# A change to a kernel

A Trainium2 kernel in Tile for eight cores. Each change is traced through the code before it is run; then its result is given, and at the end why.

## The inputs

From the reference program:

~~~python
kernel_name = 'mk_seq_postln_d1_jaxref_r4_88f30e'
~~~

The reference program's inputs, by name, type and shape, before any split over the cores:

~~~text
L0_attn_x: bfloat16 [16, 512, 256]
L0_attn_qkv_w: bfloat16 [768, 256]
L0_attn_proj_w: bfloat16 [256, 256]
L0_attn_proj_b: bfloat16 [256]
L0_attn_slopes: bfloat16 [16]
L0_ffn_routing_W: bfloat16 [8, 256]
L0_ffn_expert_bias: bfloat16 [8]
L0_ffn_sW1: bfloat16 [256, 128]
L0_ffn_sb1: bfloat16 [128]
L0_ffn_sW2: bfloat16 [128, 256]
L0_ffn_sb2: bfloat16 [256]
L0_ffn_rW1: bfloat16 [8, 256, 128]
L0_ffn_rb1: bfloat16 [8, 128]
L0_ffn_rW2: bfloat16 [8, 128, 256]
L0_ffn_rb2: bfloat16 [8, 256]
~~~

## The kernel

This version passes the check below. Lines that stand in the diff are not repeated here, as marked.

~~~python
# ... lines 1 to 10 stand in the diff
EXP_SET = "natural_log_exp_and_others"
# ... lines 12 to 59 stand in the diff
    nc = tc.nc
    x_in = ins["L0_attn_x"]
    out = outs[0]
    consts = [nc.inline_tensor(a, name=f"const{i}") for i, a in enumerate(_constants())]
    groups = [list(range(8))]
    with (
        tc.tile_pool(name="const", bufs=1) as cp,
        tc.tile_pool(name="big", bufs=1) as bp,
        tc.tile_pool(name="work", bufs=2) as wp,
# ... lines 69 to 83 stand in the diff
        wn = bp.tile([128, 6, 256], BF, name="wn")
        wv = ins["L0_attn_qkv_w"][:, :].rearrange("(t p) c -> p t c", p=128)
# ... lines 86 to 104 stand in the diff
        pbb = bp.tile([128, 256], BF, name="pbb")
        nc.sync.dma_start(out=pbb[:], in_=ins["L0_attn_proj_b"][:].unsqueeze(0).to_broadcast([128, 256]))
        rwn = cp.tile([8, 256], BF, name="rwn")
        nc.sync.dma_start(out=rwn[:], in_=ins["L0_ffn_routing_W"][:, :])
        ebb = cp.tile([128, 8], BF, name="ebb")
        nc.sync.dma_start(out=ebb[:], in_=ins["L0_ffn_expert_bias"][:].unsqueeze(0).to_broadcast([128, 8]))
        w1 = bp.tile([128, 9, 2, 128], BF, name="w1")
        for e in range(8):
            nc.sync.dma_start(out=w1[:, e, :, :], in_=ins["L0_ffn_rW1"][e, :, :].rearrange("(t p) h -> p t h", p=128))
        nc.sync.dma_start(out=w1[:, 8, :, :], in_=ins["L0_ffn_sW1"][:, :].rearrange("(t p) h -> p t h", p=128))
        w2 = bp.tile([128, 9, 256], BF, name="w2")
        nc.sync.dma_start(out=w2[:, 0:8, :], in_=ins["L0_ffn_rW2"][:, :, :].rearrange("e h d -> h e d"))
        nc.sync.dma_start(out=w2[:, 8, :], in_=ins["L0_ffn_sW2"][:, :])
        ind = cp.tile([8, 8, 256], BF, name="ind")
        nc.sync.dma_start(out=ind[:], in_=consts[4][:, :].rearrange("e (a n) -> e a n", a=8))
        b1n = cp.tile([9, 128], BF, name="b1n")
        nc.sync.dma_start(out=b1n[0:8, :], in_=ins["L0_ffn_rb1"][:, :])
        nc.sync.dma_start(out=b1n[8:9, :], in_=ins["L0_ffn_sb1"][:].unsqueeze(0))
        b2 = cp.tile([9, 256], BF, name="b2")
        nc.sync.dma_start(out=b2[0:8, :], in_=ins["L0_ffn_rb2"][:, :])
# ... lines 125 to 137 stand in the diff
        nc.vector.scalar_tensor_tensor(sv[:], slb[:], 32.0, amask, op0=ALU.mult, op1=ALU.mult)
# ... lines 139 to 220 stand in the diff
                qg[:, b, GROUP_OF[h], lo:hi],
                sv[:, h : h + 1],
# ... lines 223 to 237 stand in the diff
                tok = pair * 2 + i
                for cc in range(2):
                    nc.tensor.matmul(
                        t[:, i, :],
                        lhsT=xT[:, b, cc, tok * 128 : tok * 128 + 128],
                        rhs=vpT[:, 0, cc, :],
                        start=cc == 0,
                        stop=cc == 1,
                    )
            nc.vector.tensor_copy(
# ... lines 248 to 305 stand in the diff
                nc.tensor.transpose(t[:, cc * 8 : cc * 8 + 8], cchunk(rwn[:], cc), ident[0:8, 0:8])
# ... lines 307 to 321 stand in the diff
            q0 = b * 512 + j0 * 128
            W = w * 128
            s = ps_s.tile([128, 2 // w, 4, W], F32, name="s")
            for i in range(2 // w):
                h = h0 + i
                g = GROUP_OF[h]
                for kb in range(4):
                    def mm(biased, c0, c1):
                        nc.tensor.matmul(
                            s[:, i, kb, c0:c1],
                            lhsT=kt[:, biased, b, g, kb * 128 : kb * 128 + 128],
                            rhs=qm[:, h, q0 + c0 : q0 + c1],
                            start=True,
                            stop=True,
                        )
                    if kb < j0:
                        mm(1, 0, W)
                    elif kb == j0:
                        mm(0, 0, 128)
                        if w == 2:
                            mm(1, 128, 256)
                    else:
                        mm(0, 0, W)
            p = pp.tile([128, 1408], BF, name="p")
            nc.scalar.activation(p[:, 0:1024], s[:].rearrange("p i k q -> p (i k q)"), ACT.Exp, scale=0.25)
            if w == 2:
                d = p[:, j0 * 256 : j0 * 256 + 768].rearrange("p (a n) -> p a n", a=2)[:, :, 0:128]
                nc.gpsimd.tensor_mul(d, d, edec[:, h0, :].unsqueeze(1).to_broadcast([128, 2, 128]))
            else:
                d = p[:, j0 * 128 : j0 * 128 + 1024].rearrange("p (a n) -> p a n", a=2)[:, :, 0:128]
                nc.gpsimd.tensor_mul(d, d, edec[:, h0 : h0 + 2, :])
            p_tiles[n] = p
        def pv(n):
            u, h0 = tiles[n]
            b, j0, w = units[u]
            W = w * 128
# ... lines 358 to 366 stand in the diff
                        c = (i * 4 + kb) * W + jq * 128
                        nc.tensor.matmul(
                            o[:, jq, hi, :],
                            lhsT=p[:, c : c + 128],
                            rhs=vt[:, b * 4 + kb, h, :],
# ... lines 372 to 387 stand in the diff
            mv = wp.tile([128, w, 2], F32, name="mv" + tag)
            for t in range(w):
                stats = wp.tile([128, 6], F32, name="bst" + tag)
                nc.vector.bn_stats(stats[:], y[:, t, :])
                nc.vector.bn_aggr(mv[:, t, :], stats[:])
            return mv
        def layernorm_rstd(mv, w, tag):
            rstd = wp.tile([128, w], F32, name="rstd" + tag)
            nc.scalar.activation(rstd[:], mv[:, :, 1], ACT.Ln, bias=eps[:])
            nc.scalar.activation(rstd[:], rstd[:], ACT.Exp, scale=-0.5)
            return rstd
        def layernorm_apply(dst, y, mv, rstd, w):
            for t in range(w):
# ... lines 401 to 411 stand in the diff
                for t in range(w):
                    nc.tensor.transpose(ot[:, cc, t * 128 : t * 128 + 128], cchunk(osb[:, t, :], cc), ident)
# ... lines 414 to 420 stand in the diff
                        y[:, t, :],
                        lhsT=osT[:, cc, t * 128 : t * 128 + 128],
                        rhs=vpT[:, 1, cc, :],
                        start=cc == 0,
                        stop=cc == 1,
                    )
            ya = wp.tile([128, w, 256], F32, name="ya")
            nc.vector.tensor_add(ya[:], y[:], xb[:, t0 : t0 + w, :])
            mv = layernorm_stats(ya, w, "a")
            yield W * 4
            rstd = layernorm_rstd(mv, w, "a")
            x1 = wp.tile([128, w, 256], BF, name="x1")
            layernorm_apply(x1, ya, mv, rstd, w)
            yield 0
            xt = ps_h.tile([128, 2, W], BF, name="h")
            for cc in range(2):
                for t in range(w):
                    nc.tensor.transpose(xt[:, cc, t * 128 : t * 128 + 128], cchunk(x1[:, t, :], cc), ident)
            x1T = wp.tile([128, 2, W], BF, name="x1T")
            nc.vector.tensor_copy(x1T[:], xt[:])
            yield W * 2
            lg_ps = ps_h.tile([128, w, 8], F32, name="h")
            for t in range(w):
                for cc in range(2):
                    nc.tensor.matmul(
                        lg_ps[:, t, :],
                        lhsT=x1T[:, cc, t * 128 : t * 128 + 128],
                        rhs=rwT[:, cc, :],
                        start=cc == 0,
                        stop=cc == 1,
                    )
            lg = wp.tile([128, w, 8], F32, name="lg")
            nc.vector.tensor_add(lg[:], lg_ps[:], ebb[:].unsqueeze(1).to_broadcast([128, w, 8]))
            ab = wp.tile([128, w, 8], F32, name="ab")
            nc.vector.scalar_tensor_tensor(ab[:], lg[:], -1.0, lg[:], op0=ALU.mult, op1=ALU.min)
            yield 100
            sp = wp.tile([128, w, 8], F32, name="sp")
            nc.scalar.activation(sp[:], ab[:], ACT.Exp)
            nc.scalar.activation(sp[:], sp[:], ACT.Ln, bias=1.0)
            nc.vector.scalar_tensor_tensor(sp[:], lg[:], 0.0, sp[:], op0=ALU.max, op1=ALU.add)
            yield 0
            av = wp.tile([128, w, 8], F32, name="av")
            nc.scalar.activation(av[:], sp[:], ACT.Ln)
            nc.scalar.activation(av[:], av[:], ACT.Exp, scale=0.5)
            cw = wp.tile([128, w, 8], BF, name="cw")
            for t in range(w):
                mx = wp.tile([128, 8], F32, name="mx")
                nc.vector.max(mx[:], lg[:, t, :])
                nc.vector.scalar_tensor_tensor(
                    cw[:, t, :], lg[:, t, :], mx[:, 1:2], av[:, t, :], op0=ALU.is_ge, op1=ALU.mult
                )
            yield 0
            E = 1024 // W
            hs = wp.tile([128, 9, W], BF, name="hs")
            g = wp.tile([128, 8, W], BF, name="g")
            cwb = wp.tile([128, 8, W], BF, name="cwb")
            wide = {}
            def hidden(part):
                wide[part] = t = ps_s.tile([128, E, W], F32, name="s")
                per = E // 2
                for bank in range(2):
                    e0 = part * E + bank * per
                    nc.tensor.matmul(
                        t[:, bank * per : bank * per + per, :],
                        lhsT=b1n[0:8, :],
                        rhs=ind[:, e0 : e0 + per, 0:W],
                        start=True,
                        stop=False,
                    )
                    for i in range(per):
                        for cc in range(2):
                            nc.tensor.matmul(
                                t[:, bank * per + i, :],
                                lhsT=w1[:, e0 + i, cc, :],
                                rhs=x1T[:, cc, :],
                                start=False,
                                stop=i == per - 1 and cc == 1,
                            )
            def hidden_shared():
                wide["s"] = t = ps_h.tile([128, W], F32, name="h")
                for cc in range(2):
                    nc.tensor.matmul(t[:], lhsT=w1[:, 8, cc, :], rhs=x1T[:, cc, :], start=cc == 0, stop=cc == 1)
            def silu(part):
                nc.scalar.activation(
                    hs[:, part * E : part * E + E, :].rearrange("p e n -> p (e n)"),
                    wide[part][:].rearrange("p e n -> p (e n)"),
                    ACT.Silu,
                )
            def weigh(part, weights):
                nc.vector.tensor_mul(g[:, part * E : part * E + E, :], hs[:, part * E : part * E + E, :], weights)
            def second(e):
                for t in range(w):
                    nc.tensor.matmul(
                        y[:, t, :],
                        lhsT=(g[:, e, :] if e < 8 else hs[:, 8, :])[:, t * 128 : t * 128 + 128],
                        rhs=w2[:, e, :],
                        start=False,
                        stop=e == 7 and t == w - 1,
                    )
            parts = range(8 // E)
            if tail:
                for part in parts:
                    hidden(part)
                hidden_shared()
            ct_ps = ps_h.tile([8, W], BF, name="h")
            for t in range(w):
                nc.tensor.transpose(ct_ps[:, t * 128 : t * 128 + 128], cw[:, t, :], ident)
            cT = wp.tile([9, W], BF, name="cT")
            nc.vector.memset(cT[:], 1.0)
            nc.vector.tensor_copy(cT[0:8, :], ct_ps[:])
            if not tail:
                cd = dp.tile([8, W], BF, name=f"cd{u}")
                nc.sync.dma_start(out=cd[:], in_=cT[0:8, :])
                nc.sync.dma_start(
                    out=cwb[:].rearrange("p e n -> p (e n)"),
                    in_=cd[:].flatten().unsqueeze(0).to_broadcast([128, 8 * W]),
                )
                yield W
                for part in parts:
                    hidden(part)
                hidden_shared()
            nc.scalar.preload_act_table_set(SILU_SET)
            for part in parts:
                silu(part)
# ... lines 545 to 551 stand in the diff
                    y[:, t, :], lhsT=cT[:, t * 128 : t * 128 + 128], rhs=b2[:], start=False, stop=False
                )
            yield W * 4
            if tail:
                for part in parts:
                    t = ps_s.tile([128, E, W], F32, name="s")
                    for e in range(E):
                        for k in range(w):
                            nc.tensor.matmul(
                                t[:, e, k * 128 : k * 128 + 128],
                                lhsT=cw[:, k, part * E + e : part * E + e + 1].to_broadcast([128, 128]),
                                rhs=ident,
                                start=True,
                                stop=True,
                            )
                    weigh(part, t[:])
            else:
                for part in parts:
                    weigh(part, cwb[:, part * E : part * E + E, :])
                yield 0
            step = 3 if w == 1 else 2
            for i, e in enumerate([8, 0, 1, 2, 3, 4, 5, 6, 7]):
                second(e)
                if i % step == step - 1:
                    yield step * w * 256
            mv = layernorm_stats(y, w, "b")
            yield 0
# ... lines 579 to 584 stand in the diff
                inc = cc.remote_dma_broadcast_einops(
                    every[:],
                    res[:].rearrange("p t c -> p (t c)"),
                    remote_sem=recv,
                    repeat="R p f -> S p R f",
                )
                cc.wait_inc(recv, inc, acquire=[every[:]])
            for t in range(w):
                ov = out[:, :, :].rearrange("(r b) (j p) c -> b j p r c", b=2, p=128)[b, j0 + t]
                nc.sync.dma_start(out=ov, in_=every[:, :, t * 256 : t * 256 + 256])
            yield 0
# ... lines 596 to 629 stand in the diff
~~~

## The check

Each version is built for the chip and then run in the instruction-level simulator with its race detector on. The run must end, and the outputs must be finite and agree with the reference within bounds. A version can fail by a data race, a semaphore race, a deadlock, NaN or inf, wrong values, a read of memory that it has not written, or a refusal by the build. The simulator fills memory that was never written with NaN and refuses most reads of bytes that still belong to an earlier tile. Tile gives a tile its slot at its first write; tiles of one tag take their slots in the order in which the code first writes them, while other ready work may be reordered; a deadlock over slots is found when the kernel is built. The race detector takes semaphore waits and drains, with what follows from them, as order. Queue order serves between TensorE's matmuls and transposes, except in the row-tile case below; on another engine it does not order a compute instruction's write after an earlier compute instruction's read, whatever the distance. It also counts as data races, when nothing orders them, two engines on one PSUM bank and 32-partition quadrant, reads included; two matmuls from different row tiles of one tiling mode into one bank and quadrant; and two Pool instructions in which different Q7 cores both read or both write the same 16 partitions, the cores being counted from each operand's start partition. A wait on an engine's compute instruction covers its earlier compute instructions. Most reads of SBUF or PSUM bytes last written under another tensor's name are refused, padding included.

## Change 1, to the kernel above

~~~diff
--- before.py
+++ after.py
@@ -1,10 +1,10 @@
-import math
 import ml_dtypes
 import numpy as np
 from concourse import bass, mybir
 from concourse.bass import MemoryType
 BF = mybir.dt.bfloat16
 F32 = mybir.dt.float32
+U32 = mybir.dt.uint32
 ACT = mybir.ActivationFunctionType
 ALU = mybir.AluOpType
 AX = mybir.AxisListType
@@ -12,48 +12,44 @@
 SILU_SET = "silu_and_others"
 GROUPS = [(0, 6), (6, 5), (11, 5)]
 GROUP_OF = [g for g, (_, n) in enumerate(GROUPS) for _ in range(n)]
-KR = 96
+HALF = 64
+KR = 112
 def input_shard_spec():
     return {"L0_attn_x": (("core_a", "core_b", "hbm"), None, None)}
 def _constants():
     bf = ml_dtypes.bfloat16
     ident = np.eye(128, dtype=np.float32)
-    perm = np.zeros((128, 128), np.float32)
-    for j in range(128):
-        base, d = j // 16 * 16, j % 16
-        perm[base + (d + 8) % 16, j] = 1.0
     inv = (1.0 / 10000.0 ** (np.arange(0, 16, 2, dtype=np.float32) / np.float32(16))).astype(np.float32)
     ang = (np.arange(512, dtype=np.float32)[:, None] * inv[None, :]).astype(np.float32)
-    sin = np.tile(np.sin(ang), (1, 2)).T
-    cos = np.tile(np.cos(ang), (1, 2)).T
-    sgn = np.where(np.arange(16) < 8, -1.0, 1.0)[:, None]
-    cost = np.tile(cos, (8, 1))
-    sint = np.tile(sin * sgn, (8, 1))
+    sin = np.tile(np.sin(ang).T, (8, 1))
+    cos = np.tile(np.cos(ang).T, (16, 1))
+    sin = np.concatenate([sin, -sin], axis=0)
     dist = np.minimum(np.arange(128)[:, None] - np.arange(128)[None, :], 0).astype(np.float32)
     hmask = np.zeros((128, 16), np.float32)
     amask = np.zeros((128, 16), np.float32)
     amask[KR : KR + 11] = 1.0
     for g0, n in GROUPS:
         for i in range(n):
-            hmask[i * 16 : i * 16 + 16, g0 + i] = 1.0
+            for half in (0, HALF):
+                hmask[half + i * 8 : half + i * 8 + 8, g0 + i] = 1.0
     k = np.arange(512)
-    krow = np.zeros((32, 512), np.float32)
+    krow = np.zeros((16, 512), np.float32)
     krow[0] = k % 128
     krow[1] = k // 128 * 128
     krow[2:11] = 1.0
-    qrow = np.zeros((32, 512), np.float32)
+    qrow = np.zeros((16, 512), np.float32)
     qrow[0:2] = 1.0
     for i in range(9):
         qrow[2 + i] = -(2.0**i) * (k >> i & 1)
+    ind = np.zeros((8, 8, 256), np.float32)
+    for e in range(8):
+        ind[e, e, :] = 1.0
     pack = lambda *a: np.ascontiguousarray(np.concatenate(a, axis=1).astype(bf))
-    ind = np.zeros((8, 4, 2, 256), np.float32)
-    for e in range(8):
-        ind[e, e // 2, e % 2, :] = 1.0
     return (
-        pack(ident, perm),
-        pack(cost, sint),
+        pack(ident),
+        pack(cos, sin),
         pack(dist, hmask, amask),
-        pack(krow, qrow),
+        pack(np.zeros_like(krow), krow, qrow),
         pack(ind.reshape(8, 2048)),
     )
 def kernel(tc, ins, outs):
@@ -69,15 +65,15 @@
         tc.tile_pool(name="dram", bufs=1, space=MemoryType.DRAM) as dp,
         tc.tile_pool(name="ppool", bufs=5) as pp,
         tc.tile_pool(name="ps", bufs=2, space=MemoryType.PSUM) as ps_s,
-        tc.tile_pool(name="po", bufs=1, space=MemoryType.PSUM) as ps_o,
         tc.tile_pool(name="ph", bufs=2, space=MemoryType.PSUM) as ps_h,
         tc.tile_pool(name="py", bufs=1, space=MemoryType.PSUM) as ps_y,
+        tc.tile_pool(name="po", bufs=2, space=MemoryType.PSUM) as ps_o,
         nc.allow_low_precision(reason="bf16 activations"),
         tc.manual_schedule(engines={mybir.EngineType.PE, mybir.EngineType.Activation}),
     ):
-        idp = cp.tile([128, 256], BF, name="idp")
-        nc.sync.dma_start(out=idp[:], in_=consts[0][:, :])
-        ident, perm = idp[:, 0:128], idp[:, 128:256]
+        ident_t = cp.tile([128, 128], BF, name="ident")
+        ident = ident_t[:]
+        nc.sync.dma_start(out=ident, in_=consts[0][:, :])
         xs = bp.tile([128, 8, 256], BF, name="xs")
         xv = x_in[:, :, :].flatten_outer_dims().rearrange("(t p) c -> p t c", p=128)
         nc.scalar.dma_start(out=xs[:, 0:4, :], in_=xv[:, 0:4, :])
@@ -86,19 +82,24 @@
         nc.sync.dma_start(out=wn[:, 0:4:2, :], in_=wv[:, 0:4:2, :])
         cst = cp.tile([128, 2, 512], BF, name="cst")
         nc.sync.dma_start(out=cst[:], in_=consts[1][:, :].rearrange("p (t n) -> p t n", t=2))
-        nc.scalar.dma_start(out=wn[:, 4:6, :], in_=wv[:, 4:6, :])
         dm = cp.tile([128, 160], BF, name="dm")
-        nc.sync.dma_start(out=dm[:], in_=consts[2][:, :])
+        nc.scalar.dma_start(out=dm[:], in_=consts[2][:, :])
         dist, hmask, amask = dm[:, 0:128], dm[:, 128:144], dm[:, 144:160]
         slb = cp.tile([128, 16], BF, name="slb")
         nc.scalar.dma_start(out=slb[:], in_=ins["L0_attn_slopes"][:].unsqueeze(0).to_broadcast([128, 16]))
-        nc.sync.dma_start(out=wn[:, 1:4:2, :], in_=wv[:, 1:4:2, :])
         kt = bp.tile([128, 2, 2, 3, 512], BF, name="kt")
         qg = bp.tile([128, 2, 3, 512], BF, name="qg")
-        kq = consts[3][:, :].rearrange("r (t n) -> r t n", t=2)
-        for b in range(2):
-            nc.gpsimd.dma_start(out=kt[KR:128, 1, b, :, :], in_=kq[:, 0:1, :].to_broadcast([32, 3, 512]))
-            nc.gpsimd.dma_start(out=qg[KR:128, b, :, :], in_=kq[:, 1:2, :].to_broadcast([32, 3, 512]))
+        kq = consts[3][:, :].rearrange("r (t n) -> r t n", t=3)
+        for v in range(2):
+            nc.gpsimd.dma_start(
+                out=kt[KR:128, v, :, :, :].rearrange("p b g n -> p (b g) n"),
+                in_=kq[:, v : v + 1, :].to_broadcast([16, 6, 512]),
+            )
+        nc.gpsimd.dma_start(
+            out=qg[KR:128, :, :, :].rearrange("p b g n -> p (b g) n"), in_=kq[:, 2:3, :].to_broadcast([16, 6, 512])
+        )
+        nc.scalar.dma_start(out=wn[:, 4:6, :], in_=wv[:, 4:6, :])
+        nc.sync.dma_start(out=wn[:, 1:4:2, :], in_=wv[:, 1:4:2, :])
         nc.sync.dma_start(out=xs[:, 4:8, :], in_=xv[:, 4:8, :])
         pwn = bp.tile([128, 2, 256], BF, name="pwn")
         nc.sync.dma_start(out=pwn[:], in_=ins["L0_attn_proj_w"][:, :].rearrange("(t p) c -> p t c", p=128))
@@ -125,13 +126,10 @@
         nc.sync.dma_start(out=b2[8:9, :], in_=ins["L0_ffn_sb2"][:].unsqueeze(0))
         nc.scalar.preload_act_table_set(EXP_SET)
         qm = bp.tile([128, 16, 1024], BF, name="qm")
-        U32 = mybir.dt.uint32
         warm = cp.tile([128, 512], BF, name="warm")
         nc.vector.memset(warm[:], 0.0)
-        for b in range(2):
-            nc.gpsimd.memset(kt[KR:128, 0, b, :, :].bitcast(U32), 0)
-            nc.gpsimd.memset(kt[64:KR, :, b, 1:3, :].bitcast(U32), 0)
-            nc.gpsimd.memset(qg[64:KR, b, 1:3, :].bitcast(U32), 0)
+        wg = bp.tile([128, 2, 2, 3, 128], BF, name="wg")
+        nc.vector.memset(wg[:].rearrange("p a c g n -> p (a c g n)").bitcast(U32), 0)
         sl8 = cp.tile([128, 16], F32, name="sl8")
         nc.vector.tensor_scalar(sl8[:], slb[:], 8.0, None, op0=ALU.mult)
         sv = cp.tile([128, 16], F32, name="sv")
@@ -139,82 +137,81 @@
         nc.vector.tensor_add(sv[:], sv[:], hmask)
         edec = bp.tile([128, 16, 128], BF, name="edec")
         vt = bp.tile([128, 8, 16, 17], BF, name="vt")
-        nc.vector.memset(vt[:, :, :, 16:17], 1.0)
-        wT = bp.tile([128, 2, 4, 256], BF, name="wT")
+        nc.gpsimd.memset(vt[:, :, :, 16:17], 1.0)
         xT = bp.tile([128, 2, 2, 512], BF, name="xT")
         vpT = bp.tile([128, 2, 2, 256], BF, name="vpT")
         wps = ps_h.tile([128, 512], F32, name="h")
         for i in range(9):
             nc.tensor.matmul(wps[:], lhsT=warm[:, 0:128], rhs=warm[:], start=True, stop=True)
-        def xpose8(dst, srcs, engine, pool=None, name="s"):
-            t = (pool or ps_s).tile([128, 1024], BF, name=name)
-            for i, (src, idm) in enumerate(srcs):
-                nc.tensor.transpose(t[:, i * 128 : (i + 1) * 128], src, idm)
-            for i, d in enumerate(dst):
-                e = engine if engine != "both" else ("act" if i % 2 == 0 else "dve")
-                w = 1024 // len(dst)
-                src = t[:, i * w : (i + 1) * w]
-                if len(d.shape) == 3:
-                    src = src.rearrange("p (a n) -> p a n", a=d.shape[1])
-                if e == "act":
-                    nc.scalar.copy(d, src)
-                else:
-                    nc.vector.tensor_copy(d, src)
         def cchunk(t, cc):
             return t[:, cc * 128 : (cc + 1) * 128]
-        def w_pose(half, engine, **kw):
-            srcs = []
+        def copy(engine, dst, src):
+            if engine == "act":
+                nc.scalar.copy(dst, src)
+            elif engine == "pool":
+                nc.gpsimd.tensor_copy(dst, src)
+            else:
+                nc.vector.tensor_copy(dst, src)
+        def w_rows(g, t, heads, first, engines):
+            g0, n = GROUPS[g]
+            lo, hi = heads
+            for which in range(2):
+                src = t[:, which, :, (lo - first) * 16 : (hi - first) * 16].rearrange(
+                    "p c (h a d) -> p c h a d", a=2, d=8
+                )
+                for half in range(2):
+                    dst = wg[:, which, :, g, half * HALF + (lo - g0) * 8 : half * HALF + (hi - g0) * 8]
+                    copy(engines[which], dst.rearrange("p c (h d) -> p c h d", d=8), src[:, :, :, half, :])
+        def w_pose(half, pool, name):
+            t = pool.tile([128, 2, 2, 128], BF, name=name)
+            for which in range(2):
+                for cc in range(2):
+                    nc.tensor.transpose(t[:, which, cc, :], cchunk(wn[:, which * 2 + half, :], cc), ident)
+            return t
+        def x_pose(b, engines, pool, name):
+            t = pool.tile([128, 2, 512], BF, name=name)
             for cc in range(2):
-                for t in (half, 2 + half):
-                    for idm in (ident, perm):
-                        srcs.append((cchunk(wn[:, t, :], cc), idm))
-            xpose8([wT[:, cc, :, half * 128 : half * 128 + 128] for cc in range(2)], srcs, engine, **kw)
-        def x_pose(b, engine, **kw):
-            srcs = [(cchunk(xs[:, b * 4 + t, :], cc), ident) for cc in range(2) for t in range(4)]
-            xpose8([xT[:, b, cc, :] for cc in range(2)], srcs, engine, **kw)
-        def vp_pose(engine, **kw):
-            srcs = []
-            for w, base in ((wn, 4), (pwn, 0)):
-                for cc in range(2):
-                    for t in range(2):
-                        srcs.append((cchunk(w[:, base + t, :], cc), ident))
-            xpose8([vpT[:, a, :, :].rearrange("p c n -> p (c n)") for a in range(2)], srcs, engine, **kw)
-        x_pose(0, "both")
-        w_pose(0, "both")
-        def rope(b, g, which, pool, lo=0, hi=512):
-            g0, n = GROUPS[g]
-            R = n * 16
+                for i in range(4):
+                    nc.tensor.transpose(t[:, cc, i * 128 : i * 128 + 128], cchunk(xs[:, b * 4 + i, :], cc), ident)
+            for cc in range(2):
+                copy(engines[cc], xT[:, b, cc, :], t[:, cc, :])
+        def vp_pose(a):
+            src, base = ((wn, 4), (pwn, 0))[a]
+            t = ps_h.tile([128, 2, 256], BF, name="h")
+            for cc in range(2):
+                for i in range(2):
+                    nc.tensor.transpose(t[:, cc, i * 128 : i * 128 + 128], cchunk(src[:, base + i, :], cc), ident)
+            nc.vector.tensor_copy(vpT[:, a, :, :], t[:])
+        x_pose(0, ("act", "dve"), ps_s, "s")
+        w0 = w_pose(0, ps_s, "s")
+        w_rows(0, w0, (0, 6), 0, ("dve", "act"))
+        def rope(b, g, which, pool, lo=0, hi=512, early=False):
             w = hi - lo
+            t = (ps_s if early else ps_h).tile([128, 512], F32, name="s" if early else "h")
+            for cc in range(2):
+                nc.tensor.matmul(
+                    t[:, 0:w],
+                    lhsT=wg[:, which, cc, g, :],
+                    rhs=xT[:, b, cc, lo:hi],
+                    start=cc == 0,
+                    stop=cc == 1,
+                )
+            src = t
+            if early:
+                src = wp.tile([128, 512], BF, name="ropein")
+                nc.scalar.copy(src[:, 0:w], t[:, 0:w])
+            yield 1024
             tmp = wp.tile([128, 2, 512], BF, name="ropetmp")
-            parts = None
-            if pool == "s":
-                t = ps_s.tile([128, 2, 512], F32, name="s")
-                parts = [t[0:R, r, 0:w] for r in range(2)]
-            for r in range(2):
-                dst = parts[r] if parts else ps_h.tile([128, 512], F32, name="h")[0:R, 0:w]
-                for cc in range(2):
-                    nc.tensor.matmul(
-                        dst,
-                        lhsT=wT[:, cc, which * 2 + r, g0 * 16 : g0 * 16 + R],
-                        rhs=xT[:, b, cc, lo:hi],
-                        start=cc == 0,
-                        stop=cc == 1,
-                    )
-                if not parts:
-                    nc.vector.tensor_mul(tmp[0:R, r, 0:w], dst, cst[0:R, r, lo:hi])
-                    yield
-            if parts:
-                nc.vector.tensor_mul(tmp[0:R, :, 0:w], t[0:R, :, 0:w], cst[0:R, :, lo:hi])
-            a0, a1 = tmp[0:R, 0, 0:w], tmp[0:R, 1, 0:w]
+            nc.vector.tensor_mul(tmp[0:HALF, 1, 0:w], src[HALF:128, 0:w], cst[HALF:128, 1, lo:hi])
+            nc.vector.tensor_mul(tmp[HALF:128, 1, 0:w], src[0:HALF, 0:w], cst[0:HALF, 1, lo:hi])
+            nc.vector.tensor_mul(tmp[:, 0, 0:w], src[:, 0:w], cst[:, 0, lo:hi])
+            a0, a1 = tmp[0:KR, 0, 0:w], tmp[0:KR, 1, 0:w]
             if which == 1:
-                nc.vector.tensor_add(kt[0:R, 0, b, g, lo:hi], a0, a1)
-                if parts:
-                    nc.vector.tensor_add(kt[0:R, 1, b, g, lo:hi], a0, a1)
-                else:
-                    nc.gpsimd.tensor_copy(kt[0:R, 1, b, g, lo:hi], kt[0:R, 0, b, g, lo:hi])
+                nc.vector.tensor_add(kt[0:KR, 0, b, g, lo:hi], a0, a1)
+                copy("act" if early else "pool", kt[0:KR, 1, b, g, lo:hi], kt[0:KR, 0, b, g, lo:hi])
             else:
-                nc.vector.tensor_add(qg[0:R, b, g, lo:hi], a0, a1)
-            yield
+                nc.vector.tensor_add(qg[0:KR, b, g, lo:hi], a0, a1)
+            yield 0
         def qmask(b, h, lo=0, hi=512):
             nc.vector.tensor_scalar(
                 qm[:, h, b * 512 + lo : b * 512 + hi],
@@ -223,15 +220,19 @@
                 None,
                 op0=ALU.mult,
             )
-        def group(b, g, pool="h"):
-            yield from rope(b, g, 1, pool)
-            yield from rope(b, g, 0, pool)
+        def decay(h):
+            nc.scalar.activation(edec[:, h, :], dist, ACT.Exp, scale=sl8[:, h : h + 1])
+        def group(b, g):
+            yield from rope(b, g, 1, ps_h)
+            yield from rope(b, g, 0, ps_h)
             g0, n = GROUPS[g]
             for h in range(g0, g0 + n):
                 qmask(b, h)
-                if (h - g0) % 2:
-                    yield
-            yield
+                if b == 0:
+                    decay(h)
+                yield 0
+            done.add((b, 0, g))
+            done.add((b, 2, g))
         def vproj(b, pair):
             t = ps_h.tile([128, 2, 256], F32, name="h")
             for i in range(2):
@@ -248,58 +249,18 @@
                 vt[:, b * 4 + pair * 2 : b * 4 + pair * 2 + 2, :, 0:16],
                 t[:].rearrange("p t (h d) -> p t h d", h=16),
             )
-            yield
         def run(gen):
             for _ in gen:
                 pass
-        run(rope(0, 0, 1, "s"))
-        run(rope(0, 0, 0, "s", 0, 256))
+        run(rope(0, 0, 1, None, early=True))
+        run(rope(0, 0, 0, None, 0, 256, early=True))
         for h in range(2):
             qmask(0, h, 0, 256)
-        for h in range(16):
-            nc.scalar.activation(edec[:, h, :], dist, ACT.Exp, scale=sl8[:, h : h + 1])
-        done = set()
-        def startup():
-            for h in range(2, 6):
-                qmask(0, h, 0, 256)
-            done.add(("q", 0, 0, 0))
-            yield
-            vp_pose("dve", pool=ps_h, name="h")
-            yield from vproj(0, 0)
-            yield from vproj(0, 1)
-            done.add(("v", 0))
-            w_pose(1, "dve", pool=ps_h, name="h")
-            for g in range(1, 3):
-                yield from group(0, g)
-                done.add(("q", 0, 0, g))
-                done.add(("q", 0, 2, g))
-            yield from rope(0, 0, 0, "h", 256, 512)
-            for h in range(6):
-                qmask(0, h, 256, 512)
-                if h % 2:
-                    yield
-            done.add(("q", 0, 2, 0))
-            x_pose(1, "dve", pool=ps_h, name="h")
-            yield
-            yield from small_pose()
-            done.add("small")
-            yield from vproj(1, 0)
-            yield from vproj(1, 1)
-            done.add(("v", 1))
-            for g in range(3):
-                yield from group(1, g)
-                done.add(("q", 1, 0, g))
-                done.add(("q", 1, 2, g))
-        prep = startup()
-        def need(key):
-            while key not in done:
-                stopped = next(prep, "end") == "end"
-                assert key in done or not stopped, key
-        xb = bp.tile([128, 8, 256], BF, name="xb")
-        for t in range(8):
-            nc.gpsimd.tensor_add(xb[:, t, :], xs[:, t, :], pbb[:])
+        for h in range(3):
+            decay(h)
         rwT = cp.tile([128, 2, 8], BF, name="rwT")
         b1T = cp.tile([128, 9], F32, name="b1T")
+        xb = bp.tile([128, 8, 256], BF, name="xb")
         def small_pose():
             t = ps_h.tile([128, 512], BF, name="h")
             for cc in range(2):
@@ -307,15 +268,72 @@
             nc.tensor.transpose(t[:, 16:25], b1n[:], ident[0:9, 0:9])
             nc.vector.tensor_copy(rwT[:], t[:, 0:16].rearrange("p (c e) -> p c e", c=2))
             nc.vector.tensor_copy(b1T[:], t[:, 16:25])
-            yield
+        done = set()
+        def startup():
+            for h in range(2, 6):
+                qmask(0, h, 0, 256)
+            done.add((0, 0, 0))
+            yield 0
+            vp_pose(0)
+            yield 512
+            for pair in range(2):
+                vproj(0, pair)
+                yield 1024
+            done.add(("v", 0))
+            for h in range(3, 6):
+                decay(h)
+            yield from rope(0, 0, 0, None, 256, 512)
+            for h in range(6):
+                qmask(0, h, 256, 512)
+                if h % 2:
+                    yield 0
+            done.add((0, 2, 0))
+            w1_ = w_pose(1, ps_h, "h")
+            w_rows(1, w1_, (8, 11), 8, ("dve", "dve"))
+            w_rows(2, w1_, (11, 16), 8, ("dve", "dve"))
+            yield 512
+            w0_ = w_pose(0, ps_h, "h")
+            w_rows(1, w0_, (6, 8), 0, ("dve", "dve"))
+            yield 512
+            yield from group(0, 1)
+            yield from group(0, 2)
+            x_pose(1, ("dve", "dve"), ps_h, "h")
+            yield 1024
+            yield from group(1, 0)
+            vp_pose(1)
+            yield 512
+            small_pose()
+            yield 100
+            done.add("small")
+            for t in range(8):
+                nc.gpsimd.tensor_add(xb[:, t, :], xs[:, t, :], pbb[:])
+                if t % 2:
+                    yield 0
+            done.add("xb")
+            for pair in range(2):
+                vproj(1, pair)
+                yield 1024
+            done.add(("v", 1))
+            yield from group(1, 1)
+            yield from group(1, 2)
+        prep = startup()
+        def need(key):
+            spent = 0
+            while key not in done:
+                c = next(prep, None)
+                assert key in done or c is not None, key
+                spent += c or 0
+            return spent
         units = [(0, 0, 2), (0, 2, 2), (1, 0, 2), (1, 2, 1), (1, 3, 1)]
         tiles = []
-        for u, (_, _, w) in enumerate(units):
-            hw = 2 // w
-            tiles += [(u, h) for h in range(0, 16, hw)]
+        for g0, n in GROUPS:
+            tiles += [(u, h) for u in range(2) for h in range(g0, g0 + n)]
+        for u in range(2, len(units)):
+            tiles += [(u, h) for h in range(0, 16, 2 // units[u][2])]
         p_tiles = {}
         pv_tiles = {}
         o_tiles = {}
+        finished = []
         def scores(n):
             u, h0 = tiles[n]
             b, j0, w = units[u]
@@ -358,9 +376,10 @@
             p = p_tiles.pop(n)
             for i in range(2 // w):
                 h = h0 + i
-                hb, hi = divmod(h, 8)
+                g0, gn = GROUPS[GROUP_OF[h]]
+                hi = h - g0
                 if hi == 0:
-                    pv_tiles[u] = ps_o.tile([128, w, 8, 17], F32, name="o")
+                    pv_tiles[u] = ps_o.tile([128, 2, 6, 17], F32, name="o")
                 o = pv_tiles[u]
                 for jq in range(w):
                     for kb in range(4):
@@ -372,16 +391,18 @@
                             start=kb == 0,
                             stop=kb == 3,
                         )
-                if hi == 7:
-                    if hb == 0:
-                        o_tiles[u] = wp.tile([128, w, 256], BF, name="osb")
-                    r = wp.tile([128, w, 8], F32, name="rsum")
-                    nc.vector.reciprocal(r[:], o[:, :, :, 16])
+                if hi == gn - 1:
+                    if u not in o_tiles:
+                        o_tiles[u] = wp.tile([128, w, 256], BF, name="osb", bufs=3)
+                    r = wp.tile([128, 2, 6], F32, name="rsum")
+                    nc.vector.reciprocal(r[:, 0:w, 0:gn], o[:, 0:w, 0:gn, 16])
                     nc.vector.tensor_mul(
-                        o_tiles[u][:, :, hb * 128 : hb * 128 + 128].rearrange("p j (h d) -> p j h d", h=8),
-                        o[:, :, :, 0:16],
-                        r[:].unsqueeze(3).to_broadcast([128, w, 8, 16]),
+                        o_tiles[u][:, :, g0 * 16 : (g0 + gn) * 16].rearrange("p j (h d) -> p j h d", d=16),
+                        o[:, 0:w, 0:gn, 0:16],
+                        r[:, 0:w, 0:gn].unsqueeze(3).to_broadcast([128, w, gn, 16]),
                     )
+                    if h == 15:
+                        finished.append(u)
         eps = cp.tile([128, 1], F32, name="eps")
         nc.vector.memset(eps[:], 1e-5)
         def layernorm_stats(y, w, tag):
@@ -401,11 +422,11 @@
                 nc.vector.tensor_scalar(
                     dst[:, t, :], y[:, t, :], mv[:, t, 0:1], rstd[:, t : t + 1], op0=ALU.subtract, op1=ALU.mult
                 )
+        lock = []
         def post(u, tail=False):
             b, j0, w = units[u]
             W = w * 128
             t0 = b * 4 + j0
-            ybank, yname = (ps_o, "o") if tail else (ps_y, "y")
             osb = o_tiles[u]
             ot = ps_h.tile([128, 2, W], BF, name="h")
             for cc in range(2):
@@ -414,7 +435,7 @@
             osT = wp.tile([128, 2, W], BF, name="osT")
             nc.vector.tensor_copy(osT[:], ot[:])
             yield W * 2
-            y = ybank.tile([128, w, 256], F32, name=yname)
+            y = ps_h.tile([128, w, 256], F32, name="h")
             for t in range(w):
                 for cc in range(2):
                     nc.tensor.matmul(
@@ -545,7 +566,10 @@
             nc.scalar.activation(hs[:, 8, :], wide["s"][:], ACT.Silu, bias=b1T[:, 8:9])
             nc.scalar.preload_act_table_set(EXP_SET)
             yield W * 18 + 2048
-            y = ybank.tile([128, w, 256], F32, name=yname)
+            while lock:
+                yield 0
+            lock.append(u)
+            y = ps_y.tile([128, w, 256], F32, name="y")
             nc.tensor.matmul(y[:], lhsT=ident, rhs=x1[:], start=True, stop=False)
             for t in range(w):
                 nc.tensor.matmul(
@@ -579,6 +603,7 @@
             rstd = layernorm_rstd(mv, w, "b")
             res = wp.tile([128, w, 256], BF, name="res")
             layernorm_apply(res, y, mv, rstd, w)
+            lock.clear()
             every = bp.tile([128, 8, w * 256], BF, name=f"every{u}")
             with tc.collective(replica_groups=groups, shared_outs=[every[:]], sems=1) as cc:
                 (recv,) = cc.sems
@@ -596,34 +621,37 @@
         LAG = 2
         N = len(tiles)
         posts = []
-        waiting = []
-        def advance(gen):
-            return next(gen, None)
+        credit = 0
+        def step(f):
+            c = next(f, None)
+            if c is None:
+                posts.remove(f)
+                return 0
+            return c
+        def after(n):
+            pv(n)
+            while finished:
+                need("small")
+                need("xb")
+                u = finished.pop(0)
+                posts.append(post(u, u == len(units) - 1))
         for n in range(N):
             u, h = tiles[n]
             b, j0, w = units[u]
-            if u and tiles[n - LAG][0] == u and tiles[n - LAG][1] == 0:
-                need("small")
-                waiting.append(post(u - 1))
             if n >= 2:
-                need(("q", b, min(j0, 2), GROUP_OF[h + 2 // w - 1]))
+                credit -= need((b, min(j0, 2), GROUP_OF[h + 2 // w - 1]))
             scores(n)
-            advance(prep)
-            if not posts and waiting:
-                posts.append(waiting.pop(0))
+            credit = min(credit + (500 if n < 30 else 1300), 2000)
+            if credit > -1500:
+                credit -= next(prep, 0)
             for f in list(posts):
-                if next(f, "end") == "end":
-                    posts.remove(f)
+                if credit > 0:
+                    credit -= step(f)
             if n >= LAG:
                 need(("v", units[tiles[n - LAG][0]][0]))
-                pv(n - LAG)
+                after(n - LAG)
         for n in range(N - LAG, N):
-            pv(n)
-        rest = posts + waiting
-        for f in rest[:-1]:
-            run(f)
-        last = post(len(units) - 1, True)
-        rest = rest[-1:]
-        live = [last] + rest
-        while live:
-            live = [f for f in live if next(f, "end") != "end"]
+            after(n)
+        while posts:
+            for f in list(posts):
+                step(f)
~~~

### Trace

1. Hunks in order.
 - Imports: `math` is dropped and `U32` moves up.
 - Constants: `KR` goes 96 to 112, with `HALF = 64`. The RoPE tables are split in halves, `krow`/`qrow` have 16 rows, and `ind` is rebuilt.
 - Pools: `po` goes to `bufs=2` and moves last.
 - Loads: `ident_t`; `kt`/`qg` rows 112:128 by Pool DMA; reordered `wn` and `dm` loads.
 - Setup: `wg` is zeroed and replaces `wT`; `vt` ones go to Pool.
 - Prep: `w_rows`, `w_pose`, `x_pose`, `vp_pose`, and `rope` with one projection and cross-half multiplies; `decay` per head.
 - Schedule: `startup` with costs, `need`, tile order by head group, `finished`, `credit`.
 - `pv`: tile `[128, 2, 6, 17]` tagged "o", per group; `osb` with `bufs=3`.
 - `post`: first `y` in `ps_h`, second in `ps_y`, guarded by `lock`.

2. Imports. Every omitted range of the kernel appears in the diff, and no printed line uses `math.`. This closes.

3. RoPE algebra. `wg` columns are `half * HALF + (lo - g0) * 8`, so for 6 heads they are 0:48 and 64:112. The Vector memset clears the remaining columns before `w_rows`. Row i*8+d takes frequency d: `cos` is 8×16 = 128 rows, and `sin` is 64 rows plus 64 rows of `-sin`. `tmp[0:HALF, 1]` gets x2·(−sin) and `tmp[HALF:128, 1]` gets x1·sin. That is the old rotation, where sign −1 belonged to d<8. In `w_rows(2, w1_, (11, 16), 8, ...)` the source columns are 48:128 of a 128-wide chunk, which is in range.

4. Are the cross-half multiplies legal? Early, `src[HALF:128]` and `cst[HALF:128]` both lie in SBUF and both start at partition 64. Only the output starts at 0. The Trainium skill's Vector hang condition concerns two SBUF inputs starting in different quadrants, and these share one. In the later calls `src` is PSUM, so there is one PSUM input. This closes.

5. Rows 112:128. `pack(np.zeros_like(krow), krow, qrow)` gives [16, 1536], read with t=3. `v=0` puts zeros in `kt[..., 0]`, `v=1` puts `krow`, and slot 2 puts `qrow`. `amask[112:123]` matches the 11 used rows. Engines write only `[0:KR]`, starting at 0; rows 112:128 are reached by DMA. So every row read by `lhsT=kt[:, biased, ...]` is written.

6. Is `edec[:, 3]` read before `decay(3)` is traced?
 - n=0: prep runs its first step and `(0,0,0)` is done.
 - n=1: credit 1000, `vp_pose(0)` costs 512.
 - n=2: `vproj(0, 0)` costs 1024, then `need(("v", 0))` runs `vproj(0, 1)`. The next resume adds ("v", 0), runs `decay(3..5)` and reaches the first yield of `rope`.
 - n=3: `scores(3)` follows.
 So the writer comes first. Heads 6 and up are covered because `done.add((b, 0, g))` stands after the decay loop of `group`, and `need` waits for it.

7. Posts. `after` calls `need("small")` and `need("xb")` before `post` begins. `vp_pose(1)`, which `post` also needs, precedes "small". u0 ends at n=26 and u1 at n=31; u2, u3 and u4 end at 47, 55 and 63. The `y` in `ps_h` is written and consumed by `nc.vector.tensor_add(ya[:], ...)` before the next yield. The second `y` is taken only with `lock` empty, and `lock.clear()` follows its last traced reader. Could a third post need a two-slot work tile still held by the oldest? List order lets older posts step first, and u0 is about 20 iterations ahead of u2. No cycle is visible in these trips.

8. PSUM, since `po` doubles. The limit is 128 × 16 KiB, that is 8 banks of 2 KiB.
 - "s": `[128, 2 // w, 4, W]` F32 is 1024 words = 4096 bytes = 2 banks for either w; two bufs make 4 banks. `hidden` uses `[128, E, W]` with E·W = 1024, also 2 banks.
 - "h": the largest is `[128, 512]` F32 or `[128, w, 256]` F32 with w=2, 2048 bytes = 1 bank; two bufs make 2 banks.
 - "y": `[128, 2, 256]` F32 is 2048 bytes, 1 bank.
 - "o": `[128, 2, 6, 17]` F32 is 204 words = 816 bytes.
 Before the change "o" had one buf: 4+1+2+1 = 8 banks, exactly full. Now there are two.

9. Do the two "o" slots fit in one bank? By bytes, 8192+4096+2048+1632 = 15968, which is below 16384. Putting `po` last would let both slots lie in the eighth bank if slots were packed by bytes. But Tile pads a PSUM tile to one bank, and two live tiles never share a bank. So "o" takes 2 banks, and the sum is 4+2+1+2 = 9 banks = 18432 bytes per partition against 16384. All four pools are open together in one `with`, so nothing is freed in between. The allocation cannot be met.

10. If the slots were packed instead, would sharing be safe? With u0 and u1 interleaved by group, `pv` for u1 writes its "o" by TensorE after u0's group closes, while Vector runs `nc.vector.reciprocal(r[:, 0:w, 0:gn], o[...])` on the other tile. The Trainium skill's PSUM page makes a TensorE write beside a Vector read of one bank and quadrant a collision, even at disjoint columns. Tile serialises such pairs within a tensor, and these are two tensors. That reading would therefore lead to a bank race rather than a clean run.

11. Weighing. The RoPE rewrite, masks, prep order and post order hold in the trips traced. The PSUM budget does not: one bank more than exists, on every schedule and before any instruction runs. The bank race would come first only if slots were packed by bytes. The forecast is a refusal by the build for lack of PSUM space.

Verdict before the run: the build refuses it (chance of passing: 14 in 100).

### Result

The version was refused by the build.

~~~text
ValueError: Not enough space for pool "po" with 4 kb per partition, max_allocated=0 in MemoryType.PSUM. There was 1 banks left
Pool allocated at kernel.py:80
~~~

## Trying a fix

Steps 8 and 9 found it. The message's 4 kb for pool "po" is two slots padded to one 2 KiB bank each; "1 banks left" is 8 minus 4 for "s", 2 for "h" and 1 for "y". The changed `bufs=2` asks for the ninth bank. One slot suffices, because each head group's "o" tile closes before the next opens.

~~~diff
--- before.py
+++ after.py
@@ -68,5 +68,5 @@
         tc.tile_pool(name="ph", bufs=2, space=MemoryType.PSUM) as ps_h,
         tc.tile_pool(name="py", bufs=1, space=MemoryType.PSUM) as ps_y,
-        tc.tile_pool(name="po", bufs=2, space=MemoryType.PSUM) as ps_o,
+        tc.tile_pool(name="po", bufs=1, space=MemoryType.PSUM) as ps_o,
         nc.allow_low_precision(reason="bf16 activations"),
         tc.manual_schedule(engines={mybir.EngineType.PE, mybir.EngineType.Activation}),
~~~

The banks become 4 + 2 + 1 + 1 = 8, which fits. With one "o" slot, the first matmul of a new group waits for the Vector reciprocal and multiply of the previous group, both traced earlier. At `h0 = 10` the group changes inside one `pv`, and the same order holds. The multiply can also wait for an "osb" slot, but u0's transposes should be traced long before u3 needs it. A fault in the posts' work slots, hidden until now, is the main risk. Chance of passing: 79 in 100.

The patched version passed the check.

The run confirms that eight banks fit and that one "o" slot brings no deadlock, race or wrong value in the check. The patched version was not run on a chip. The patch cures the fault. It gives up the added slot, so TensorE cannot fill the next head group's "o" tile while VectorE still reads the last one. Taking one slot from `ph` would also free a bank, but that was not tried. The pass tests the other hunks only together.

## Why change 1 failed

The deciding limit, eight PSUM banks per partition, comes from the Trainium skill's PSUM page. That every PSUM slot is padded to a whole bank is Tile's rule, and the size printed in the refusal confirms it. Before the change the single slot of `po` filled the eighth bank exactly, so the budget had no spare bank but was met.

On a chip. The build refuses this version, so no program exists and nothing reaches a chip.

The trace in hindsight. The forecast was right, and steps 8 and 9 decided it. Their sums recount correctly: 18432 bytes against 16384, while packing by bytes would have fitted at 15968.

Step 10 rests on a hypothetical packing of two tiles into one bank and was not run. The refusal shows that the slots are not packed so.

The patched version keeps the RoPE, prep and post lines of steps 3 to 7, so its pass supports those closings. Step 7 argued the absence of a slot cycle from a few trips. The pass shows that none arises with one "o" slot, on the whole schedule as built.

To carry over. When a change raises `bufs` on a PSUM pool, count whole 2 KiB banks per slot over all pools open together, not bytes. Two small tiles that are live together fit in one bank only as slices of one allocated tile.
